# A change to a kernel

A Trainium2 kernel in Tile for eight cores. Each change is traced through the code before it is run; then its result is given, and at the end why.

## The inputs

From the reference program:

~~~python
kernel_name = 'mk_prb_d1_jaxref_r4_046dae'
~~~

The reference program's inputs, by name, type and shape, before any split over the cores:

~~~text
L0_attn_hidden_states: bfloat16 [2, 1024, 1024]
L0_attn_Wqkv: bfloat16 [3072, 1024]
L0_attn_q_ln_w: bfloat16 [1024]
L0_attn_q_ln_b: bfloat16 [1024]
L0_attn_k_ln_w: bfloat16 [1024]
L0_attn_k_ln_b: bfloat16 [1024]
L0_attn_Wout: bfloat16 [1024, 1024]
L0_ffn_weight_real: bfloat16 [1024, 1024]
L0_ffn_bias: bfloat16 [1024]
~~~

## The kernel

This version passes the check below.

~~~python
import numpy as np
import ml_dtypes
from concourse import act_sets, bass, mybir
BF = mybir.dt.bfloat16
F32 = mybir.dt.float32
AF = mybir.ActivationFunctionType
OP = mybir.AluOpType
AX = mybir.AxisListType
LN_EXP_SET = next(i for i, a in enumerate(act_sets.SETS) if a.name == "natural_log_exp_and_others")
P = 128
S = 1024
D = 1024
NB = 8
NCH = 4
HPC = 8
DT = 8
ISQ = 32.0 ** -0.5
EPS = 1e-5
MASK = -30000.0
GROUP8 = [list(range(8))]
def input_shard_spec():
    four = ("core_b", "hbm")
    return {
        "L0_attn_hidden_states": ("core_a", None, None),
        "L0_attn_Wout": (four, None),
        "L0_ffn_weight_real": (four, None),
        "L0_ffn_bias": (four,),
        "L0_attn_q_ln_w": (four,),
        "L0_attn_q_ln_b": (four,),
        "L0_attn_k_ln_w": (four,),
        "L0_attn_k_ln_b": (four,),
    }
def _split3(a):
    bf = ml_dtypes.bfloat16
    a = a.astype(np.float32)
    hi = a.astype(bf)
    r = a - hi.astype(np.float32)
    mid = r.astype(bf)
    lo = (r - mid.astype(np.float32)).astype(bf)
    return np.stack([hi, mid, lo], -1)
def _alibi_table():
    slopes = 2.0 ** (-(np.arange(1, 33, dtype=np.float32) * np.float32(0.25)))
    pos = np.arange(S, dtype=np.float32)
    t = np.zeros((8, P, NB, HPC, 3), ml_dtypes.bfloat16)
    for core in range(8):
        for h in range(HPC):
            t[core, :, :, h, :] = (
                _split3(np.float32(slopes[(core % 4) * HPC + h] / ISQ) * pos).reshape(NB, P, 3).transpose(1, 0, 2)
            )
    return t.reshape(8, P, NB * HPC * 3)
def _spread(tc, out, in_, stream):
    with tc.collective(replica_groups=GROUP8, shared_outs=[out], sems=1, stream=stream) as cc:
        (recv,) = cc.sems
        inc = cc.remote_dma_broadcast_einops(out, in_, remote_sem=recv, repeat="R p f -> S p R f")
        cc.wait_inc(recv, inc, acquire=[out])
def kernel(tc, ins, outs):
    nc = tc.nc
    out = outs[0]
    x = ins["L0_attn_hidden_states"]
    wqkv = ins["L0_attn_Wqkv"]
    pid = nc.sync.partition_id()
    grp = pid % 4
    pid_v = nc.vector.partition_id()
    base_v = (pid_v // 4) * 4
    col_v = (pid_v % 4) * 256
    pid_t = nc.tensor.partition_id()
    base_t = (pid_t // 4) * 4
    table = nc.inline_tensor(_alibi_table(), name="alibi_table")
    tri_d = nc.inline_tensor(
        np.tile(np.tril(np.full((P, P), MASK, np.float32), -1), (1, 2)).astype(ml_dtypes.bfloat16), name="tri_const"
    )
    ident_d = nc.inline_tensor(np.eye(P, dtype=ml_dtypes.bfloat16), name="ident_const")
    from contextlib import ExitStack
    with ExitStack() as st:
        con = st.enter_context(tc.sbuf_pool(name="con", bufs=1))
        wk = st.enter_context(tc.sbuf_pool(name="wk", bufs=2))
        w2 = st.enter_context(tc.sbuf_pool(name="w2", bufs=2))
        w4 = st.enter_context(tc.sbuf_pool(name="w4", bufs=4))
        pp = st.enter_context(tc.sbuf_pool(name="pp", bufs=8))
        psS = st.enter_context(tc.psum_pool(name="psS", bufs=2))
        psM = st.enter_context(tc.psum_pool(name="psM", bufs=2))
        psT = st.enter_context(tc.psum_pool(name="psT", bufs=1))
        psO = st.enter_context(tc.psum_pool(name="psO", bufs=1))
        ident = con.tile([P, P], BF, name="ident")
        xs = con.tile([P, NB, D], BF, name="xs")
        wraw = con.tile([P, 10, D], BF, name="wraw")
        xv = x[0].rearrange("(n p) d -> p n d", p=P)
        wf = ins["L0_ffn_weight_real"]
        wo = ins["L0_attn_Wout"]
        lnb = con.tile([P, 2, 512], BF, name="lnb")
        pad = con.tile([P, NB, 2, HPC, 64], BF, name="pad")
        tab = con.tile([P, NB, HPC, 3], BF, name="tab")
        tri = con.tile([P, 2 * P], BF, name="tri")
        bias = con.tile([1, 256], BF, name="bias")
        def load_x(i, n):
            nc.sync.dma_start(out=xs[:, i:i + n, :], in_=xv[:, i:i + n, :])
        def load_w(part):
            nc.sync.dma_start(
                out=wraw[:, 2 * part:2 * part + 2, :],
                in_=wqkv[bass.ds(grp * 256 + part * 1024, 256), :].rearrange("(j p) d -> p j d", p=P),
            )
        load_x(0, 1)
        nc.sync.dma_start(out=ident[:], in_=ident_d[:, :])
        load_x(1, 1)
        load_w(0)
        load_w(1)
        load_x(2, 2)
        nc.sync.dma_start(out=tab[:].rearrange("p a h s -> p (a h s)"),
                          in_=table[bass.ds(pid, 1), :, :].rearrange("o p f -> (o p) f"))
        nc.sync.dma_start(out=tri[:], in_=tri_d[:, :])
        load_w(2)
        for t, nm in enumerate(("q_ln_w", "k_ln_w", "q_ln_b", "k_ln_b")):
            nc.sync.dma_start(
                out=lnb[:, t // 2, (t % 2) * 256:(t % 2) * 256 + 256],
                in_=ins["L0_attn_" + nm][:].unsqueeze(0).broadcast_to([P, 256]),
            )
        load_x(4, 2)
        load_x(6, 2)
        nc.sync.dma_start(out=wraw[:, 6:8, :], in_=wf.rearrange("(j p) d -> p j d", p=P))
        nc.sync.dma_start(out=wraw[:, 8:10, :], in_=wo.rearrange("(j p) d -> p j d", p=P))
        nc.sync.dma_start(out=bias[:], in_=ins["L0_ffn_bias"][:].unsqueeze(0))
        ones1 = con.tile([1, P], BF, name="ones1")
        nc.gpsimd.memset(ones1[:], 1.0)
        nc.gpsimd.memset(pad[:, :, :, :, 32:64].rearrange("p a t h d -> p (a t) h d"), 0.0)
        nc.gpsimd.memset(pad[:, :, 0, :, 32:35], 1.0)
        nc.gpsimd.memset(pad[:, :, 1, :, 35:40], 1.0)
        nc.gpsimd.tensor_copy(pad[:, :, 1, :, 32:35], tab[:])
        nc.gpsimd.tensor_scalar(pad[:, :, 0, :, 35:38], tab[:], -1.0, None, OP.mult)
        epsb = con.tile([P, 1], F32, name="epsb")
        nc.vector.memset(epsb[:], EPS)
        nc.scalar.add_instruction(
            mybir.InstLoadActFuncSet(
                name=nc.get_next_instruction_name(), engine=mybir.EngineType.Activation,
                act_func_set_id=LN_EXP_SET, ins=[], outs=[],
            )
        )
        vaug = con.tile([P, NB, HPC, 33], BF, name="vaug")
        nc.gpsimd.memset(vaug[:], 1.0)
        xnT = con.tile([P, DT, S], BF, name="xnT")
        wT = con.tile([P, DT, 10 * P], BF, name="wT")
        QT = con.tile([P, 4, S], BF, name="QT")
        KT = con.tile([P, 4, S], BF, name="KT")
        def evac(eng, dst, src):
            if eng == "a":
                nc.scalar.copy(dst, src)
            else:
                nc.vector.tensor_copy(dst, src)
        def weight(part, eng):
            src = wraw[:, 2 * part:2 * part + 2, :]
            if part == 3:
                ws = wk.tile([P, 2, D], BF, name="wsc")
                asum = wk.tile([P, 2], F32, name="asum")
                for j in range(2):
                    nc.scalar.activation(ws[:, j, :], src[:, j, :], AF.Abs, accum_out=asum[:, j:j + 1])
                al = wk.tile([P, 2], F32, name="al")
                nc.vector.tensor_scalar(al[:], asum[:], 1.0 / D, None, OP.mult)
                sg = wk.tile([P, 2, D], BF, name="wsg")
                nc.scalar.activation(sg[:], src, AF.Sign)
                ws = wk.tile([P, 2, D], BF, name="wsc")
                for j in range(2):
                    nc.vector.tensor_scalar(ws[:, j, :], sg[:, j, :], al[:, j:j + 1], None, OP.mult)
                src = ws[:]
            tp = psS.tile([P, DT, 2, P], BF, name="sp")
            for j in range(2):
                for d in range(DT):
                    nc.tensor.transpose(tp[:, d, j, :], src[:, j, d * P:(d + 1) * P], ident[:])
            evac(eng, wT[:, :, part * 256:part * 256 + 256], tp[:].rearrange("p d j c -> p d (j c)"))
        def rstd_of(var_ap, shape, name):
            lv = w4.tile(shape, F32, name=name + "l")
            nc.scalar.activation(lv[:], var_ap, AF.Ln, bias=epsb[:])
            rs = w4.tile(shape, F32, name=name + "r")
            nc.scalar.activation(rs[:], lv[:], AF.Exp, scale=-0.5)
            return rs
        def xpair(c, eng):
            tp = psS.tile([P, DT, 2, P], BF, name="sp")
            for b in range(2):
                mv = w4.tile([P, 2], F32, name="xmv")
                bn = w4.tile([P, 2, 6], F32, name="xbn")
                for h in range(2):
                    nc.vector.bn_stats(bn[:, h, :], xs[:, 2 * c + b, h * 512:(h + 1) * 512])
                nc.vector.bn_aggr(mv[:], bn[:].rearrange("p a b -> p (a b)"))
                rs = rstd_of(mv[:, 1:2], [P, 1], "x")
                xn = w4.tile([P, D], BF, name="xn")
                nc.vector.tensor_scalar(xn[:], xs[:, 2 * c + b, :], mv[:, 0:1], rs[:], OP.subtract, OP.mult)
                for d in range(DT):
                    nc.tensor.transpose(tp[:, d, b, :], xn[:, d * P:(d + 1) * P], ident[:])
            evac(eng, xnT[:, :, c * 256:c * 256 + 256], tp[:].rearrange("p d j c -> p d (j c)"))
        def proj(ps_ap, i, w0, n):
            for d in range(DT):
                nc.tensor.matmul(
                    ps_ap, lhsT=xnT[:, d, i * P:(i + 1) * P], rhs=wT[:, d, w0:w0 + n],
                    start=(d == 0), stop=(d == DT - 1),
                )
        def qk_chunk(c):
            st_s = w4.tile([P, 24], F32, name="st_s")
            raws = []
            for b in range(2):
                i = 2 * c + b
                ps = psM.tile([P, 512], F32, name="pm")
                proj(ps[:], i, 0, 512)
                raw = w4.tile([P, 512], BF, name="raw")
                nc.vector.tensor_scalar(raw[:], ps[:], 8.0, -8.0, OP.min, OP.max)
                for t in range(2):
                    o = (2 * b + t) * 6
                    nc.vector.bn_stats(st_s[:, o:o + 6], raw[:, t * 256:(t + 1) * 256])
                raws.append(raw)
            st_a = w4.tile([P, 8, 24], F32, name="st_a")
            _spread(tc, st_a[:], st_s[:], "st")
            return raws, st_a
        def qk_finish(c, raws, st_a):
            mv = wk.tile([P, 4, 2], F32, name="qmv")
            stc = wk.tile([P, 4, 4, 6], F32, name="stc")
            nc.vector.tensor_copy(stc[:], st_a[:, bass.ds(base_v, 4), :].rearrange("p r (k s) -> p k r s", s=6))
            for k in range(4):
                nc.vector.bn_aggr(mv[:, k, :], stc[:, k].rearrange("p r s -> p (r s)"))
            rs = rstd_of(mv[:, :, 1:2].rearrange("p a b -> p (a b)"), [P, 4], "q")
            for b in range(2):
                i = 2 * c + b
                nrm = wk.tile([P, 512], BF, name="nrm")
                for t in range(2):
                    k = 2 * b + t
                    nc.vector.tensor_scalar(
                        nrm[:, t * 256:(t + 1) * 256], raws[b][:, t * 256:(t + 1) * 256],
                        mv[:, k, 0:1], rs[:, k:k + 1], OP.subtract, OP.mult,
                    )
                nw = wk.tile([P, 512], BF, name="nw")
                nc.vector.tensor_tensor(nw[:], nrm[:], lnb[:, 0, :], OP.mult)
                dst = pad[:, i, :, :, 0:32]
                nc.vector.tensor_tensor(
                    dst, nw[:].rearrange("p (t h d) -> p t h d", t=2, d=32),
                    lnb[:, 1, :].rearrange("p (t h d) -> p t h d", t=2, d=32), OP.add,
                )
            transposes(c, 1, KT)
            transposes(c, 0, QT)
        def transposes(c, t, dst):
            tp = psT.tile([P, 4, 256], BF, name="tp")
            for b in range(2):
                for pr in range(4):
                    nc.tensor.transpose(
                        tp[:, pr, b * P:(b + 1) * P],
                        pad[:, 2 * c + b, t, 2 * pr:2 * pr + 2, :].rearrange("p h d -> p (h d)"),
                        ident[:],
                    )
            nc.vector.tensor_copy(dst[:, :, c * 256:(c + 1) * 256], tp[:])
        def v_chunk(c):
            ps = psM.tile([P, 512], F32, name="pm")
            for b in range(2):
                proj(ps[:, b * 256:(b + 1) * 256], 2 * c + b, 512, 256)
            nc.vector.tensor_scalar(
                vaug[:, 2 * c:2 * c + 2, :, 0:32],
                ps[:].rearrange("p (b h d) -> p b h d", b=2, d=32), 8.0, -8.0, OP.min, OP.max,
            )
        def attention(c):
            q0 = c * 256
            osb = wk.tile([P, 2, HPC, 32], BF, name="osb")
            for pr in range(4):
                O = psO.tile([P, 2, 2, 33], F32, name="O")
                for j in range(c + 1):
                    diag = j == c
                    sp = psS.tile([P, 2, 512], F32, name="sp")
                    pt = pp.tile([P, 2, 512], BF, name="pt")
                    if diag:
                        for h in range(2):
                            nc.tensor.matmul(
                                sp[:, h, 0:256], lhsT=ident[:], rhs=tri[:], start=True, stop=False, skip_group_check=True,
                            )
                    for kk in range(2):
                        kb = 2 * j + kk
                        for h in range(2):
                            r = slice(64 * h, 64 * h + 64)
                            if not diag:
                                dst = sp[:, h, kk * 256:kk * 256 + 256]
                            elif kk == 0:
                                dst = sp[:, h, :].rearrange("p (t c) -> p t c", t=2)[:, :, 0:P]
                            else:
                                dst = sp[:, h, P:2 * P]
                            lo = P if (diag and kk == 1) else 0
                            nc.tensor.matmul(
                                dst, lhsT=KT[r, pr, kb * P:(kb + 1) * P], rhs=QT[r, pr, q0 + lo:q0 + 256],
                                start=not diag, stop=True, skip_group_check=True,
                            )
                    n = 384 if diag else 512
                    nc.scalar.activation(pt[:, :, 0:n], sp[:, :, 0:n], AF.Exp, scale=ISQ)
                    for kk in range(2):
                        kb = 2 * j + kk
                        for qb in range(2):
                            if kb > 2 * c + qb:
                                continue
                            off = (P if kk else 256 * qb) if diag else kk * 256 + qb * P
                            for h in range(2):
                                nc.tensor.matmul(
                                    O[:, qb, h, :], lhsT=pt[:, h, off:off + P], rhs=vaug[:, kb, 2 * pr + h, :],
                                    start=(kb == 0 and qb == 0 and h == 0), stop=(kb == 2 * c + qb),
                                    skip_group_check=True,
                                )
                rc = w4.tile([P, 2, 2, 1], F32, name="rc")
                nc.vector.reciprocal(rc[:], O[:, :, :, 32:33])
                nc.vector.tensor_tensor(
                    osb[:, :, 2 * pr:2 * pr + 2, :], O[:, :, :, 0:32], rc[:].broadcast_to([P, 2, 2, 32]), OP.mult
                )
            tp = psT.tile([P, 2, 256], BF, name="tp")
            for g in range(2):
                for qb in range(2):
                    nc.tensor.transpose(
                        tp[:, g, qb * P:(qb + 1) * P],
                        osb[:, qb, 4 * g:4 * g + 4, :].rearrange("p h d -> p (h d)"), ident[:],
                    )
            ot = wk.tile([P, 512], BF, name="ot")
            nc.vector.tensor_copy(ot[:], tp[:].rearrange("p a b -> p (a b)"))
            oall = w2.tile([P, 8, 512], BF, name="oall")
            _spread(tc, oall[:], ot[:], "o")
            return oall
        def finish(c, oall):
            ps = psM.tile([P, 512], F32, name="pm")
            for qb in range(2):
                po = ps[:, qb * 256:(qb + 1) * 256]
                i = 2 * c + qb
                nc.tensor.matmul(po, lhsT=ones1[:], rhs=bias[:], start=True, stop=False)
                for d in range(DT):
                    nc.tensor.matmul(po, lhsT=xnT[:, d, i * P:(i + 1) * P], rhs=wT[:, d, 768:1024], start=False, stop=False)
                for dt in range(DT):
                    o = (dt % 2) * 256 + qb * P
                    nc.tensor.matmul(
                        po, lhsT=oall[:, bass.ds(base_t + dt // 2, 1), o:o + P].rearrange("p o f -> p (o f)"),
                        rhs=wT[:, dt, 1024:1280], start=False, stop=(dt == DT - 1),
                    )
            fin = wk.tile([P, 512], BF, name="fin")
            nc.vector.tensor_tensor(
                fin[:].rearrange("p (a b) -> p a b", a=2), ps[:].rearrange("p (a b) -> p a b", a=2),
                xs[:, 2 * c:2 * c + 2, bass.ds(col_v, 256)], OP.add
            )
            allf = w2.tile([P, 8, 512], BF, name="allf")
            _spread(tc, allf[:], fin[:], "out")
            for b in range(2):
                for qb in range(2):
                    t0 = c * 256 + qb * P
                    nc.sync.dma_start(
                        out=out[b, t0:t0 + P, :].rearrange("p (r e) -> p r e", r=4),
                        in_=allf[:, 4 * b:4 * b + 4, qb * 256:(qb + 1) * 256],
                    )
        pend = [None] * NCH
        oalls = [None] * NCH
        xpair(0, "v")
        weight(0, "a")
        weight(1, "v")
        pend[0] = qk_chunk(0)
        xpair(1, "a")
        pend[1] = qk_chunk(1)
        weight(2, "a")
        v_chunk(0)
        qk_finish(0, *pend[0])
        oalls[0] = attention(0)
        xpair(2, "a")
        pend[2] = qk_chunk(2)
        v_chunk(1)
        qk_finish(1, *pend[1])
        oalls[1] = attention(1)
        xpair(3, "v")
        pend[3] = qk_chunk(3)
        v_chunk(2)
        qk_finish(2, *pend[2])
        oalls[2] = attention(2)
        weight(3, "v")
        weight(4, "v")
        v_chunk(3)
        qk_finish(3, *pend[3])
        finish(0, oalls[0])
        finish(1, oalls[1])
        oalls[3] = attention(3)
        finish(2, oalls[2])
        finish(3, oalls[3])
~~~

## The check

Each version is built for the chip and then run in the instruction-level simulator with its race detector on. The run must end, and the outputs must be finite and agree with the reference within bounds. A version can fail by a data race, a semaphore race, a deadlock, NaN or inf, wrong values, a read of memory that it has not written, or a refusal by the build. The simulator fills memory that was never written with NaN and refuses most reads of bytes that still belong to an earlier tile. Tile gives a tile its slot at its first write; tiles of one tag take their slots in the order in which the code first writes them, while other ready work may be reordered; a deadlock over slots is found when the kernel is built.

## Change 1, to the kernel above

~~~diff
--- before.py
+++ after.py
@@ -94,21 +94,23 @@
         bias = con.tile([1, 256], BF, name="bias")
         def load_x(i, n):
             nc.sync.dma_start(out=xs[:, i:i + n, :], in_=xv[:, i:i + n, :])
-        def load_w(part):
+        def load_w(part, j, n):
             nc.sync.dma_start(
-                out=wraw[:, 2 * part:2 * part + 2, :],
-                in_=wqkv[bass.ds(grp * 256 + part * 1024, 256), :].rearrange("(j p) d -> p j d", p=P),
+                out=wraw[:, 2 * part + j:2 * part + j + n, :],
+                in_=wqkv[bass.ds(grp * 256 + part * 1024 + j * P, n * P), :].rearrange("(j p) d -> p j d", p=P),
             )
         load_x(0, 1)
         nc.sync.dma_start(out=ident[:], in_=ident_d[:, :])
         load_x(1, 1)
-        load_w(0)
-        load_w(1)
+        load_w(0, 0, 1)
+        load_w(0, 1, 1)
+        load_w(1, 0, 1)
+        load_w(1, 1, 1)
         load_x(2, 2)
         nc.sync.dma_start(out=tab[:].rearrange("p a h s -> p (a h s)"),
                           in_=table[bass.ds(pid, 1), :, :].rearrange("o p f -> (o p) f"))
         nc.sync.dma_start(out=tri[:], in_=tri_d[:, :])
-        load_w(2)
+        load_w(2, 0, 2)
         for t, nm in enumerate(("q_ln_w", "k_ln_w", "q_ln_b", "k_ln_b")):
             nc.sync.dma_start(
                 out=lnb[:, t // 2, (t % 2) * 256:(t % 2) * 256 + 256],
@@ -145,94 +147,120 @@
                 nc.scalar.copy(dst, src)
             else:
                 nc.vector.tensor_copy(dst, src)
-        def weight(part, eng):
-            src = wraw[:, 2 * part:2 * part + 2, :]
-            if part == 3:
-                ws = wk.tile([P, 2, D], BF, name="wsc")
-                asum = wk.tile([P, 2], F32, name="asum")
+        def flip(src, dst, c0, eng, early):
+            if early:
+                tp = psS.tile([P, DT, 2, P], BF, name="sp")
                 for j in range(2):
-                    nc.scalar.activation(ws[:, j, :], src[:, j, :], AF.Abs, accum_out=asum[:, j:j + 1])
-                al = wk.tile([P, 2], F32, name="al")
-                nc.vector.tensor_scalar(al[:], asum[:], 1.0 / D, None, OP.mult)
-                sg = wk.tile([P, 2, D], BF, name="wsg")
-                nc.scalar.activation(sg[:], src, AF.Sign)
-                ws = wk.tile([P, 2, D], BF, name="wsc")
+                    for d in range(DT):
+                        nc.tensor.transpose(tp[:, d, j, :], src(j)[:, d * P:(d + 1) * P], ident[:])
+                    yield
+                evac(eng, dst[:, :, c0:c0 + 256], tp[:].rearrange("p d j c -> p d (j c)"))
+                yield
+            else:
                 for j in range(2):
-                    nc.vector.tensor_scalar(ws[:, j, :], sg[:, j, :], al[:, j:j + 1], None, OP.mult)
-                src = ws[:]
-            tp = psS.tile([P, DT, 2, P], BF, name="sp")
+                    tp = psT.tile([P, DT, P], BF, name="tp")
+                    for d in range(DT):
+                        nc.tensor.transpose(tp[:, d, :], src(j)[:, d * P:(d + 1) * P], ident[:])
+                        if d == 3:
+                            yield
+                    evac(eng, dst[:, :, c0 + j * P:c0 + (j + 1) * P], tp[:])
+                    yield
+        def g_weight(part, eng, early):
+            yield from flip(lambda j: wraw[:, 2 * part + j, :], wT, part * 256, eng, early)
+        fsgn = con.tile([P, 2, D], BF, name="fsgn")
+        def sign_weight():
+            asum = w4.tile([P, 2], F32, name="asum")
             for j in range(2):
-                for d in range(DT):
-                    nc.tensor.transpose(tp[:, d, j, :], src[:, j, d * P:(d + 1) * P], ident[:])
-            evac(eng, wT[:, :, part * 256:part * 256 + 256], tp[:].rearrange("p d j c -> p d (j c)"))
+                nc.scalar.activation(fsgn[:, j, :], wraw[:, 6 + j, :], AF.Abs, accum_out=asum[:, j:j + 1])
+                yield
+            al = w4.tile([P, 2], F32, name="al")
+            nc.vector.tensor_scalar(al[:], asum[:], 1.0 / D, None, OP.mult)
+            for j in range(2):
+                nc.scalar.activation(wraw[:, 6 + j, :], wraw[:, 6 + j, :], AF.Sign)
+                yield
+                nc.vector.tensor_scalar(wraw[:, 6 + j, :], wraw[:, 6 + j, :], al[:, j:j + 1], None, OP.mult)
         def rstd_of(var_ap, shape, name):
             lv = w4.tile(shape, F32, name=name + "l")
             nc.scalar.activation(lv[:], var_ap, AF.Ln, bias=epsb[:])
             rs = w4.tile(shape, F32, name=name + "r")
             nc.scalar.activation(rs[:], lv[:], AF.Exp, scale=-0.5)
             return rs
-        def xpair(c, eng):
-            tp = psS.tile([P, DT, 2, P], BF, name="sp")
+        xn_of = {}
+        def g_norm(c):
+            mvs, rss = [], []
             for b in range(2):
                 mv = w4.tile([P, 2], F32, name="xmv")
                 bn = w4.tile([P, 2, 6], F32, name="xbn")
                 for h in range(2):
                     nc.vector.bn_stats(bn[:, h, :], xs[:, 2 * c + b, h * 512:(h + 1) * 512])
+                    yield
                 nc.vector.bn_aggr(mv[:], bn[:].rearrange("p a b -> p (a b)"))
-                rs = rstd_of(mv[:, 1:2], [P, 1], "x")
+                mvs.append(mv)
+                rss.append(rstd_of(mv[:, 1:2], [P, 1], "x"))
+            for b in range(2):
                 xn = w4.tile([P, D], BF, name="xn")
-                nc.vector.tensor_scalar(xn[:], xs[:, 2 * c + b, :], mv[:, 0:1], rs[:], OP.subtract, OP.mult)
-                for d in range(DT):
-                    nc.tensor.transpose(tp[:, d, b, :], xn[:, d * P:(d + 1) * P], ident[:])
-            evac(eng, xnT[:, :, c * 256:c * 256 + 256], tp[:].rearrange("p d j c -> p d (j c)"))
-        def proj(ps_ap, i, w0, n):
+                nc.vector.tensor_scalar(
+                    xn[:], xs[:, 2 * c + b, :], mvs[b][:, 0:1], rss[b][:], OP.subtract, OP.mult
+                )
+                xn_of[2 * c + b] = xn
+                yield
+        def g_xflip(c, eng, early):
+            yield from flip(lambda j: xn_of[2 * c + j][:], xnT, c * 256, eng, early)
+        def proj(ps_ap, i, w0, n, every, first=True, last=True):
             for d in range(DT):
                 nc.tensor.matmul(
                     ps_ap, lhsT=xnT[:, d, i * P:(i + 1) * P], rhs=wT[:, d, w0:w0 + n],
-                    start=(d == 0), stop=(d == DT - 1),
+                    start=(first and d == 0), stop=(last and d == DT - 1),
                 )
-        def qk_chunk(c):
-            st_s = w4.tile([P, 24], F32, name="st_s")
-            raws = []
-            for b in range(2):
-                i = 2 * c + b
-                ps = psM.tile([P, 512], F32, name="pm")
-                proj(ps[:], i, 0, 512)
-                raw = w4.tile([P, 512], BF, name="raw")
-                nc.vector.tensor_scalar(raw[:], ps[:], 8.0, -8.0, OP.min, OP.max)
-                for t in range(2):
-                    o = (2 * b + t) * 6
-                    nc.vector.bn_stats(st_s[:, o:o + 6], raw[:, t * 256:(t + 1) * 256])
-                raws.append(raw)
-            st_a = w4.tile([P, 8, 24], F32, name="st_a")
-            _spread(tc, st_a[:], st_s[:], "st")
-            return raws, st_a
-        def qk_finish(c, raws, st_a):
-            mv = wk.tile([P, 4, 2], F32, name="qmv")
-            stc = wk.tile([P, 4, 4, 6], F32, name="stc")
-            nc.vector.tensor_copy(stc[:], st_a[:, bass.ds(base_v, 4), :].rearrange("p r (k s) -> p k r s", s=6))
+                if d % every == every - 1:
+                    yield
+        raws, st_a = {}, {}
+        st_s = {}
+        def g_qk(c, b):
+            i = 2 * c + b
+            if b == 0:
+                st_s[c] = w4.tile([P, 24], F32, name="st_s")
+            ps = psM.tile([P, 512], F32, name="pm")
+            yield from proj(ps[:], i, 0, 512, 2)
+            raw = w4.tile([P, 512], BF, name="raw")
+            nc.vector.tensor_scalar(raw[:], ps[:], 8.0, -8.0, OP.min, OP.max)
+            raws[i] = raw
+            for t in range(2):
+                o = (2 * b + t) * 6
+                nc.vector.bn_stats(st_s[c][:, o:o + 6], raw[:, t * 256:(t + 1) * 256])
+            if b == 1:
+                st_a[c] = w4.tile([P, 8, 24], F32, name="st_a")
+                _spread(tc, st_a[c][:], st_s[c][:], "st")
+            yield
+        def g_ln(c):
+            mv = w4.tile([P, 4, 2], F32, name="qmv")
+            stc = w4.tile([P, 4, 4, 6], F32, name="stc")
+            nc.vector.tensor_copy(
+                stc[:], st_a[c][:, bass.ds(base_v, 4), :].rearrange("p r (k s) -> p k r s", s=6)
+            )
             for k in range(4):
                 nc.vector.bn_aggr(mv[:, k, :], stc[:, k].rearrange("p r s -> p (r s)"))
             rs = rstd_of(mv[:, :, 1:2].rearrange("p a b -> p (a b)"), [P, 4], "q")
+            yield
             for b in range(2):
                 i = 2 * c + b
                 nrm = wk.tile([P, 512], BF, name="nrm")
                 for t in range(2):
                     k = 2 * b + t
                     nc.vector.tensor_scalar(
-                        nrm[:, t * 256:(t + 1) * 256], raws[b][:, t * 256:(t + 1) * 256],
+                        nrm[:, t * 256:(t + 1) * 256], raws[i][:, t * 256:(t + 1) * 256],
                         mv[:, k, 0:1], rs[:, k:k + 1], OP.subtract, OP.mult,
                     )
+                yield
                 nw = wk.tile([P, 512], BF, name="nw")
                 nc.vector.tensor_tensor(nw[:], nrm[:], lnb[:, 0, :], OP.mult)
-                dst = pad[:, i, :, :, 0:32]
                 nc.vector.tensor_tensor(
-                    dst, nw[:].rearrange("p (t h d) -> p t h d", t=2, d=32),
+                    pad[:, i, :, :, 0:32], nw[:].rearrange("p (t h d) -> p t h d", t=2, d=32),
                     lnb[:, 1, :].rearrange("p (t h d) -> p t h d", t=2, d=32), OP.add,
                 )
-            transposes(c, 1, KT)
-            transposes(c, 0, QT)
-        def transposes(c, t, dst):
+                yield
+        def g_heads(c, t, eng):
+            dst = KT if t else QT
             tp = psT.tile([P, 4, 256], BF, name="tp")
             for b in range(2):
                 for pr in range(4):
@@ -241,89 +269,45 @@
                         pad[:, 2 * c + b, t, 2 * pr:2 * pr + 2, :].rearrange("p h d -> p (h d)"),
                         ident[:],
                     )
-            nc.vector.tensor_copy(dst[:, :, c * 256:(c + 1) * 256], tp[:])
-        def v_chunk(c):
+                yield
+            evac(eng, dst[:, :, c * 256:(c + 1) * 256], tp[:])
+            yield
+        def g_v(c):
             ps = psM.tile([P, 512], F32, name="pm")
             for b in range(2):
-                proj(ps[:, b * 256:(b + 1) * 256], 2 * c + b, 512, 256)
+                yield from proj(ps[:, b * 256:(b + 1) * 256], 2 * c + b, 512, 256, 4)
             nc.vector.tensor_scalar(
                 vaug[:, 2 * c:2 * c + 2, :, 0:32],
                 ps[:].rearrange("p (b h d) -> p b h d", b=2, d=32), 8.0, -8.0, OP.min, OP.max,
             )
-        def attention(c):
-            q0 = c * 256
-            osb = wk.tile([P, 2, HPC, 32], BF, name="osb")
-            for pr in range(4):
-                O = psO.tile([P, 2, 2, 33], F32, name="O")
-                for j in range(c + 1):
-                    diag = j == c
-                    sp = psS.tile([P, 2, 512], F32, name="sp")
-                    pt = pp.tile([P, 2, 512], BF, name="pt")
-                    if diag:
-                        for h in range(2):
-                            nc.tensor.matmul(
-                                sp[:, h, 0:256], lhsT=ident[:], rhs=tri[:], start=True, stop=False, skip_group_check=True,
-                            )
-                    for kk in range(2):
-                        kb = 2 * j + kk
-                        for h in range(2):
-                            r = slice(64 * h, 64 * h + 64)
-                            if not diag:
-                                dst = sp[:, h, kk * 256:kk * 256 + 256]
-                            elif kk == 0:
-                                dst = sp[:, h, :].rearrange("p (t c) -> p t c", t=2)[:, :, 0:P]
-                            else:
-                                dst = sp[:, h, P:2 * P]
-                            lo = P if (diag and kk == 1) else 0
-                            nc.tensor.matmul(
-                                dst, lhsT=KT[r, pr, kb * P:(kb + 1) * P], rhs=QT[r, pr, q0 + lo:q0 + 256],
-                                start=not diag, stop=True, skip_group_check=True,
-                            )
-                    n = 384 if diag else 512
-                    nc.scalar.activation(pt[:, :, 0:n], sp[:, :, 0:n], AF.Exp, scale=ISQ)
-                    for kk in range(2):
-                        kb = 2 * j + kk
-                        for qb in range(2):
-                            if kb > 2 * c + qb:
-                                continue
-                            off = (P if kk else 256 * qb) if diag else kk * 256 + qb * P
-                            for h in range(2):
-                                nc.tensor.matmul(
-                                    O[:, qb, h, :], lhsT=pt[:, h, off:off + P], rhs=vaug[:, kb, 2 * pr + h, :],
-                                    start=(kb == 0 and qb == 0 and h == 0), stop=(kb == 2 * c + qb),
-                                    skip_group_check=True,
-                                )
-                rc = w4.tile([P, 2, 2, 1], F32, name="rc")
-                nc.vector.reciprocal(rc[:], O[:, :, :, 32:33])
-                nc.vector.tensor_tensor(
-                    osb[:, :, 2 * pr:2 * pr + 2, :], O[:, :, :, 0:32], rc[:].broadcast_to([P, 2, 2, 32]), OP.mult
-                )
-            tp = psT.tile([P, 2, 256], BF, name="tp")
-            for g in range(2):
-                for qb in range(2):
-                    nc.tensor.transpose(
-                        tp[:, g, qb * P:(qb + 1) * P],
-                        osb[:, qb, 4 * g:4 * g + 4, :].rearrange("p h d -> p (h d)"), ident[:],
-                    )
-            ot = wk.tile([P, 512], BF, name="ot")
-            nc.vector.tensor_copy(ot[:], tp[:].rearrange("p a b -> p (a b)"))
-            oall = w2.tile([P, 8, 512], BF, name="oall")
-            _spread(tc, oall[:], ot[:], "o")
-            return oall
-        def finish(c, oall):
+            yield
+        oall, pfin = {}, {}
+        def g_ffn(c):
             ps = psM.tile([P, 512], F32, name="pm")
+            pfin[c] = ps
             for qb in range(2):
                 po = ps[:, qb * 256:(qb + 1) * 256]
-                i = 2 * c + qb
-                nc.tensor.matmul(po, lhsT=ones1[:], rhs=bias[:], start=True, stop=False)
+                nc.tensor.matmul(po, lhsT=ones1[:], rhs=bias[:], start=(qb == 0), stop=False, skip_group_check=True)
                 for d in range(DT):
-                    nc.tensor.matmul(po, lhsT=xnT[:, d, i * P:(i + 1) * P], rhs=wT[:, d, 768:1024], start=False, stop=False)
+                    i = 2 * c + qb
+                    nc.tensor.matmul(
+                        po, lhsT=xnT[:, d, i * P:(i + 1) * P], rhs=wT[:, d, 768:1024],
+                        start=False, stop=False, skip_group_check=True,
+                    )
+                    if d % 4 == 3:
+                        yield
+        def g_out(c):
+            ps = pfin[c]
+            for qb in range(2):
+                po = ps[:, qb * 256:(qb + 1) * 256]
                 for dt in range(DT):
                     o = (dt % 2) * 256 + qb * P
                     nc.tensor.matmul(
-                        po, lhsT=oall[:, bass.ds(base_t + dt // 2, 1), o:o + P].rearrange("p o f -> p (o f)"),
-                        rhs=wT[:, dt, 1024:1280], start=False, stop=(dt == DT - 1),
-                    )
+                        po, lhsT=oall[c][:, bass.ds(base_t + dt // 2, 1), o:o + P].rearrange("p o f -> p (o f)"),
+                        rhs=wT[:, dt, 1024:1280], start=False, stop=(dt == DT - 1), skip_group_check=True,
+                    )
+                    if dt % 4 == 3:
+                        yield
             fin = wk.tile([P, 512], BF, name="fin")
             nc.vector.tensor_tensor(
                 fin[:].rearrange("p (a b) -> p a b", a=2), ps[:].rearrange("p (a b) -> p a b", a=2),
@@ -338,34 +322,141 @@
                         out=out[b, t0:t0 + P, :].rearrange("p (r e) -> p r e", r=4),
                         in_=allf[:, 4 * b:4 * b + 4, qb * 256:(qb + 1) * 256],
                     )
-        pend = [None] * NCH
-        oalls = [None] * NCH
-        xpair(0, "v")
-        weight(0, "a")
-        weight(1, "v")
-        pend[0] = qk_chunk(0)
-        xpair(1, "a")
-        pend[1] = qk_chunk(1)
-        weight(2, "a")
-        v_chunk(0)
-        qk_finish(0, *pend[0])
-        oalls[0] = attention(0)
-        xpair(2, "a")
-        pend[2] = qk_chunk(2)
-        v_chunk(1)
-        qk_finish(1, *pend[1])
-        oalls[1] = attention(1)
-        xpair(3, "v")
-        pend[3] = qk_chunk(3)
-        v_chunk(2)
-        qk_finish(2, *pend[2])
-        oalls[2] = attention(2)
-        weight(3, "v")
-        weight(4, "v")
-        v_chunk(3)
-        qk_finish(3, *pend[3])
-        finish(0, oalls[0])
-        finish(1, oalls[1])
-        oalls[3] = attention(3)
-        finish(2, oalls[2])
-        finish(3, oalls[3])
+            yield
+        sps, pts, osbs, ots, Os = {}, {}, {}, {}, {}
+        def scores(c, pr, j):
+            q0 = c * 256
+            diag = j == c
+            sp = psS.tile([P, 2, 512], F32, name="sp")
+            if diag:
+                for h in range(2):
+                    nc.tensor.matmul(
+                        sp[:, h, 0:256], lhsT=ident[:], rhs=tri[:], start=True, stop=False, skip_group_check=True,
+                    )
+            for kk in range(2):
+                kb = 2 * j + kk
+                for h in range(2):
+                    r = slice(64 * h, 64 * h + 64)
+                    if not diag:
+                        dst = sp[:, h, kk * 256:kk * 256 + 256]
+                    elif kk == 0:
+                        dst = sp[:, h, :].rearrange("p (t c) -> p t c", t=2)[:, :, 0:P]
+                    else:
+                        dst = sp[:, h, P:2 * P]
+                    lo = P if (diag and kk == 1) else 0
+                    nc.tensor.matmul(
+                        dst, lhsT=KT[r, pr, kb * P:(kb + 1) * P], rhs=QT[r, pr, q0 + lo:q0 + 256],
+                        start=not diag, stop=True, skip_group_check=True,
+                    )
+            pt = pp.tile([P, 2, 512], BF, name="pt")
+            n = 384 if diag else 512
+            nc.scalar.activation(pt[:, :, 0:n], sp[:, :, 0:n], AF.Exp, scale=ISQ)
+            pts[c, pr, j] = pt
+        def weigh(c, pr, j):
+            diag = j == c
+            g = pr // 2
+            if j == 0 and pr % 2 == 0:
+                Os[c] = psO.tile([P, 2, 4, 33], F32, name="O")
+            O = Os[c]
+            pt = pts.pop((c, pr, j))
+            for kk in range(2):
+                kb = 2 * j + kk
+                for qb in range(2):
+                    if kb > 2 * c + qb:
+                        continue
+                    off = (P if kk else 256 * qb) if diag else kk * 256 + qb * P
+                    for h in range(2):
+                        nc.tensor.matmul(
+                            O[:, qb, (pr % 2) * 2 + h, :], lhsT=pt[:, h, off:off + P], rhs=vaug[:, kb, 2 * pr + h, :],
+                            start=(pr % 2 == 0 and kb == 0 and qb == 0 and h == 0), stop=(kb == 2 * c + qb),
+                            skip_group_check=True,
+                        )
+            if j == c and pr % 2 == 1:
+                rc = w4.tile([P, 2, 4, 1], F32, name="rc")
+                nc.vector.reciprocal(rc[:], O[:, :, :, 32:33])
+                osb = w4.tile([P, 2, 4, 32], BF, name="osb")
+                nc.vector.tensor_tensor(osb[:], O[:, :, :, 0:32], rc[:].broadcast_to([P, 2, 4, 32]), OP.mult)
+                osbs[c, g] = osb
+        def merge(c, g):
+            if g == 0:
+                ots[c] = wk.tile([P, 2, 256], BF, name="ot")
+            tp = psT.tile([P, 2, P], BF, name="tp")
+            for qb in range(2):
+                nc.tensor.transpose(tp[:, qb, :], osbs[c, g][:, qb].rearrange("p h d -> p (h d)"), ident[:])
+            nc.vector.tensor_copy(ots[c][:, g, :], tp[:].rearrange("p a b -> p (a b)"))
+            if g == 1:
+                oall[c] = w2.tile([P, 8, 512], BF, name="oall")
+                _spread(tc, oall[c][:], ots[c][:].rearrange("p a b -> p (a b)"), "o")
+        queue = []
+        done = set()
+        def pump(n):
+            while n > 0 and queue:
+                tag, gen = queue[0]
+                try:
+                    next(gen)
+                    n -= 1
+                except StopIteration:
+                    queue.pop(0)
+                    done.add(tag)
+        def require(*tags):
+            while any(t not in done for t in tags):
+                assert queue, tags
+                pump(1)
+        def run(gen):
+            for _ in gen:
+                pass
+        with tc.manual_schedule(engines={
+            mybir.EngineType.PE, mybir.EngineType.DVE, mybir.EngineType.Activation, mybir.EngineType.Pool,
+        }):
+            run(g_norm(0))
+            run(g_xflip(0, "v", True))
+            run(g_weight(0, "a", True))
+            run(g_weight(1, "v", True))
+            run(g_norm(1))
+            run(g_qk(0, 0))
+            run(g_qk(0, 1))
+            run(g_xflip(1, "a", True))
+            run(g_weight(2, "a", True))
+            run(g_v(0))
+            run(g_qk(1, 0))
+            run(g_ln(0))
+            run(g_heads(0, 1, "a"))
+            run(g_heads(0, 0, "a"))
+            run(g_qk(1, 1))
+            queue += [
+                ("norm2", g_norm(2)), ("v1", g_v(1)), ("xf2", g_xflip(2, "v", False)), ("ln1", g_ln(1)),
+                ("qk2a", g_qk(2, 0)), ("kt1", g_heads(1, 1, "v")), ("qt1", g_heads(1, 0, "v")),
+                ("norm3", g_norm(3)), ("qk2b", g_qk(2, 1)),
+                ("v2", g_v(2)), ("xf3", g_xflip(3, "v", False)), ("ln2", g_ln(2)), ("qk3a", g_qk(3, 0)),
+                ("kt2", g_heads(2, 1, "v")), ("qt2", g_heads(2, 0, "v")), ("qk3b", g_qk(3, 1)),
+                ("sgn", sign_weight()), ("v3", g_v(3)),
+                ("w3", g_weight(3, "v", False)), ("ln3", g_ln(3)),
+                ("w4", g_weight(4, "v", False)), ("kt3", g_heads(3, 1, "v")), ("qt3", g_heads(3, 0, "v")),
+                ("ffn0", g_ffn(0)), ("out0", g_out(0)), ("ffn1", g_ffn(1)), ("out1", g_out(1)),
+                ("ffn2", g_ffn(2)), ("out2", g_out(2)), ("ffn3", g_ffn(3)),
+            ]
+            steps = [(c, pr, j) for c in range(NCH) for pr in range(4) for j in range(c + 1)]
+            rate = {0: 3, 1: 3, 2: 2, 3: 2}
+            def ready(k):
+                c, pr, j = steps[k]
+                if c and pr == 0 and j == 0:
+                    require(f"qt{c}", f"v{c}")
+            late = []
+            for k in range(2):
+                scores(*steps[k])
+            for k, st_ in enumerate(steps):
+                if k + 2 < len(steps):
+                    ready(k + 2)
+                    scores(*steps[k + 2])
+                for m in late:
+                    merge(*m)
+                late = []
+                weigh(*st_)
+                c, pr, j = st_
+                if j == c and pr % 2 == 1:
+                    late.append((c, pr // 2))
+                pump(rate[c])
+            for m in late:
+                merge(*m)
+            pump(10 ** 6)
+            run(g_out(3))
~~~

### Trace

1. The hunks in order.
 - `load_w(part, j, n)`: splits the loads of `wraw` parts 0 and 1 into halves; same bytes.
 - `flip`: early form uses one `psS` "sp" tile for both j; late form uses one `psT` "tp" tile per j, with a `yield` after d == 3.
 - `sign_weight`: writes `fsgn` and rewrites `wraw[:, 6:8]`.
 - `g_norm`, `g_qk`, `g_ln`, `g_v`, `g_heads`: generator forms; tags "xn", "raw", "st_s", "st_a", "pm", "tp".
 - `g_ffn`/`g_out`: one "pm" tile shared by two generators through `pfin`.
 - `scores`/`weigh`/`merge`: split attention; O is now [P, 2, 4, 33]; `merge` takes a "tp" tile.
 - `queue`, `pump`, `require`, and `tc.manual_schedule` over PE, DVE, Activation and Pool.

2. Weight loads. `load_w(0, 1, 1)` writes `wraw[:, 1:2]` from rows grp*256 + 128 to +256. `load_w(2, 0, 2)` writes 4:6 from 256 rows. All of 0:6 is written exactly once, as before.

3. PSUM space. "sp" is 4 KiB (DT*2*P*2 B, or 2*512*4 B), two slots, so four banks. "pm" takes two banks, "tp" one (at most 2048 B), and O is 264 fp32 = 1056 B, so one. The total is eight banks and it fits.

4. O's accumulation flags. `start=(pr % 2 == 0 and kb == 0 and qb == 0 and h == 0)` is set once per O tile. The Trainium skill's PSUM page says that `first_mm` clears the whole bank's bits in the quadrants written and that later matmuls overwrite where the bit is clear. For pr odd, columns 2 and 3 are therefore first overwritten and then added to. In `g_ffn`, `start=(qb == 0)` does the same for the two halves of "pm". Both are sound.

5. `sign_weight`. The Abs pass reads `wraw[:, 6 + j]` into scratch `fsgn` with its sum into `asum`; only afterwards does Sign overwrite `wraw` in place, and the multiply by `al[:, j:j + 1]` follows. "w3" stands after "sgn" in the queue, so `wT` 768:1024 gets signed and scaled rows.

6. Slots of the w4 tags, four each. "raw": row block 4 (qk2a) takes the slot of block 0, last read in `g_ln(0)`, which is emitted earlier; block 6 (qk3a) takes block 2's, read in ln1, also earlier. "xn": blocks 4 and 5 take those of 0 and 1, transposed in `g_xflip(0)`. These close.

7. Does "tp" stay safe, with `psT` at `bufs=1`? Some generators leave a "tp" tile half used across a `yield`. In the late `flip`, `if d == 3: yield` stops after four of eight transposes. In `g_heads` the `yield` stands after each b, before `evac`. `merge` is called outside the queue and takes its own tile: `tp = psT.tile([P, 2, P], BF, name="tp")`. A merge that lands at such a point would need the sole slot while its holder still has work to be emitted. Whether that happens depends on the counts.

8. Yields per generator, in queue order, with running totals: norm2 6 (6); v1 2*2+1 = 5 (11); xf2 4 (15); ln1 5 (20); qk2a 4+1 = 5 (25); kt1 3 (28); qt1 3 (31); norm3 6 (37); qk2b 5 (42); v2 5 (47); xf3 4 (48 to 51). `pump` counts only a successful `next`; a StopIteration costs nothing.

9. Pump positions.
 - k=0: 3. k=1: 6.
 - k=2: `ready(4)` sees (1,0,0) and requires qt1 and v1. The `pump(1)` that pops qt1 also advances norm3 once, so the position is 32. The merge of (0,0), made late at k=1, lands here: norm3 holds no "tp". The pump then gives 35.
 - k=3: 38.
 - k=4: merge (0,1) at position 38, qk2b's first yield; that holds "pm", not "tp". Closed. The pump gives 41.
 - k=5: 44. k=6: 47. k=7: 50, at `rate[1]` = 3.

10. Steps 4 to 7 are (1,0,0), (1,0,1), (1,1,0), (1,1,1). At k=7, `j == c and pr % 2 == 1` holds, so `late` gets (1, 0). Position 50 is the third yield of xf3: 48 is j=0 at d == 3, 49 is after j=0's evac, 50 is j=1 at d == 3. The "tp" tile of j=1 has had d 0..3 transposed, and d 4..7 and its `evac` are not yet emitted.

11. At k=8 the code emits `scores(*steps[10])`, then `merge(1, 0)`, then `weigh`, and only then `pump(3)`, which emits d 4..7 and the evac. On PE the order is: xf3 j=1 transposes 0..3, scores, the merge's two transposes into a new "tp", weigh, xf3 j=1 transposes 4..7. The merge's first write needs the slot. Its release depends on all accessors of the xf3 tile, including transposes 4..7 and the DVE evac that reads them. These come after the merge on PE.

12. Could the scheduler move the merge behind them? The block is inside `tc.manual_schedule(engines={mybir.EngineType.PE, ...})`, which names PE, so the written order is taken to hold for that engine; the body of `manual_schedule` is not printed. With that order PE waits at the merge for work behind it in its own queue. No other engine can free the slot: the evac itself needs transposes 4..7.

13. Remaining places. "pm": queue generators run one after another, and after each `g_ffn` its own `g_out` is the next user of "pm", so at most one is open and each closes before the next. `oall[2]` reuses the slot of `oall[0]`; at k=24 the position is 105, with `out0` part emitted, and the rest follows on PE without needing `oall[2]`, so that wait resolves. `out2` comes well after `merge(2, 1)`, so no key is missing.

14. Weighing. The values, flags and spaces traced hold. The one fault is the cycle over `psT`'s single slot at k=8: the merge's transposes wait for a tile whose last four transposes stand behind them on PE. It follows from fixed counts, not from timing, and a slot deadlock is found at the build, before any simulated value. The forecast is a deadlock reported while the kernel is being built.

Verdict before the run: it deadlocks (chance of passing: 4 in 100).

### Result

The version deadlocked.

~~~text
concourse.bass_interp.DeadlockException: Deadlock detected!
Tile tp_798 (needed by I-799, InstMatmult from kernel.py::385) is waiting for a slot of tag 'tp' (without tag= or offset=, a tile's tag is its name) of pool 'psT' (bufs=1); all of that tag's slots are held by tp_785.
If the tiles on a line above must be live at the same time, raise bufs= for their tag or give some of them another tag.
Core 0, ins I-800, InstMatmult from kernel.py::385 deadlocked waiting for instruction I-799, InstMatmult from kernel.py::385 to start in instruction I-800
Core 0, ins I-801, InstTensorCopy from kernel.py::386 deadlocked waiting for instruction I-800, InstMatmult from kernel.py::385 to complete in instruction I-801
Core 0, ins I-801, InstTensorCopy from kernel.py::386 deadlocked waiting for instruction I-799, InstMatmult from kernel.py::385 to complete in instruction I-801
Core 0, ins I-803, InstMatmult from kernel.py::369 deadlocked waiting for instruction I-800, InstMatmult from kernel.py::385 to start in instruction I-803
Core 0, ins I-804, InstMatmult from kernel.py::369 deadlocked waiting for instruction I-803, InstMatmult from kernel.py::369 to start in instruction I-804
Core 0, ins I-805, InstMatmult from kernel.py::369 deadlocked waiting for instruction I-804, InstMatmult from kernel.py::369 to start in instruction I-805
Core 0, ins I-806, InstMatmult from kernel.py::369 deadlocked waiting for instruction I-804, InstMatmult from concourse/kernel
~~~

## Trying a fix

Steps 10 and 11 found this fault. Waiting tp_798, used by I-799 and I-800 at line 385, is the tile of merge(1, 0); holder tp_785 is the xf3 tile for j=1, open at position 50. The message is cut after I-806.

~~~diff
--- before.py
+++ after.py
@@ -148,4 +148,5 @@
             else:
                 nc.vector.tensor_copy(dst, src)
+        held = []
         def flip(src, dst, c0, eng, early):
             if early:
@@ -160,4 +161,5 @@
                 for j in range(2):
                     tp = psT.tile([P, DT, P], BF, name="tp")
+                    held.append(tp)
                     for d in range(DT):
                         nc.tensor.transpose(tp[:, d, :], src(j)[:, d * P:(d + 1) * P], ident[:])
@@ -165,4 +167,5 @@
                             yield
                     evac(eng, dst[:, :, c0 + j * P:c0 + (j + 1) * P], tp[:])
+                    held.pop()
                     yield
         def g_weight(part, eng, early):
@@ -263,4 +266,5 @@
             dst = KT if t else QT
             tp = psT.tile([P, 4, 256], BF, name="tp")
+            held.append(tp)
             for b in range(2):
                 for pr in range(4):
@@ -272,4 +276,5 @@
                 yield
             evac(eng, dst[:, :, c * 256:(c + 1) * 256], tp[:])
+            held.pop()
             yield
         def g_v(c):
@@ -381,4 +386,6 @@
             if g == 0:
                 ots[c] = wk.tile([P, 2, 256], BF, name="ot")
+            while held:
+                pump(1)
             tp = psT.tile([P, 2, P], BF, name="tp")
             for qb in range(2):
~~~

Every merge now emits the holder's transposes and evac first. At k=8 one pump moves position 50 to 51; later merges stand at 74, 86 and 105, with no tp open. PSUM stays at eight banks. out2 starts after 122, behind merge(2, 1). The remaining risk is a fault hidden by this one, chiefly oall[2] waiting for out0, which is still partly unemitted at 105; PE should free it. Chance of passing: 82 in 100.

The patched version passed the check.

The pass confirms that closing an open "tp" tile first is enough, and that the wait of oall[2] for out0 resolves; it says nothing of a chip, where the patched version was not run. "Every merge now emits the holder's transposes" is too wide: of eight merges, only the one at k=8 finds a holder. The list of later merges leaves out two: `merge(3, 0)` stands at 121, inside ffn2, and `merge(3, 1)` comes when the queue is empty, both with no "tp" tile open. The patch cures the fault, giving up one stretch of interleaving there. Removing the yields inside "tp" tiles would be another place.

## Why change 1 failed

The rule, from the message, is that a tile waits while all its tag's slots are held. Under a fixed order on PE and with a single slot (`bufs=1`), a holder that still has uses on PE written behind the waiting tile's first write on PE never frees the slot. Before the change no other "tp" user could come between: `transposes` and `attention` each wrote their tile's transposes and its copy in one go, with no `yield`.

On a chip. The build stops while the instructions are being ordered, so no program exists and nothing reaches a chip.

The trace in hindsight. The forecast was right, for the real cause. Steps 8 to 11 decided it: the counts 6, 11, 15, 20, 25, 28, 31, 37, 42, 47, 51, and position 50 after step (1,1,1), recount the same. Position 105 at k=24 also recounts, in the failing version and in the patched version.

Step 12 rested on the body of `manual_schedule`, which is not printed; the deadlock bears out that PE kept the written order there. Step 13's reading, that the wait of `oall[2]` resolves, is borne out by the pass of the patched version. Step 14's claim that the build finds the cycle is also settled.

To carry over. Where generators are pumped between other work under a fixed engine order, list the tiles of each tag still open at each `yield`, count which yield each outside user of that tag lands on, and check that a slot of the tag is free there or can be freed by work written earlier.
